# A change to a kernel

A Trainium2 kernel in raw Bass. Each change is traced through the code before it is run; then its result is given, and at the end why.

## The inputs

From the reference program:

~~~python
kernel_name = 'mk_xattn_seq_d2_seqx_r4_d86a6b'
~~~

The reference program's inputs, by name, type and shape:

~~~text
x: float32 [16, 512, 256]
ctx_1024: float32 [16, 64, 256]
itok_BxS_0_255: int32 [16, 512]
L0_xattn_gamma_q: float32 [256]
L0_xattn_gamma_kv: float32 [256]
L0_xattn_Wq: float32 [256, 256]
L0_xattn_Wk: float32 [256, 256]
L0_xattn_Wv: float32 [256, 256]
L0_xattn_Wo: float32 [256, 256]
L1_xattn_Wq: float32 [256, 256]
L1_xattn_bq: float32 [256]
L1_xattn_Wk: float32 [256, 256]
L1_xattn_bk: float32 [256]
L1_xattn_Wv: float32 [256, 256]
L1_xattn_bv: float32 [256]
L1_xattn_Wf: float32 [256, 256]
L1_xattn_bf: float32 [256]
L1_xattn_ln_gamma: float32 [256]
L1_xattn_ln_beta: float32 [256]
~~~

## The kernel

This version passes the check below. Parts that the changes do not touch are left out, as marked.

~~~python
import concourse.bass as bass
from concourse import mybir
from contextlib import ExitStack
B, T, D, K, H = 16, 512, 256, 64, 16
HD = D // H
P = 128
DC = D // P
TT = T // P
SHIFTS = 3
HPH = H // DC
EPS_RMS = 1.1920929e-07
EPS_DEN = 1e-06
LN_EPS = 1e-05
CT = B * K // P
RING = 3
C_ID, C_SEL, C_POS, C_EPS, C_END = 0, 128, 224, 225, 226
CENTRE, UP, DOWN = range(SHIFTS)
def xattn_pair(nc: bass.Bass, xT, ctx, ctxT, idx, vectors, wq0T, wk0T, wv0T, wo0T,
               wq1, wk1, wv1, wf1, bf1, ln_g, ln_b, consts, out):
    f32 = mybir.dt.float32
    f32r = mybir.dt.float32r
    i32 = mybir.dt.int32
    ALU = mybir.AluOpType
    ACT = mybir.ActivationFunctionType
    AX = mybir.AxisListType
    es = ExitStack()
    with es:
        def sb(name, shape, dt=f32):
            return es.enter_context(nc.sbuf_tensor(name, shape, dt))
        def sem(name):
            return es.enter_context(nc.semaphore(name))
# ... lines 32 to 86 left out
        def rows(t):
            return t.rearrange("p a b -> p (a b)").rearrange("p (t d) -> p t d", d=D)
# ... lines 89 to 94 left out
        wkv = vfd[:, 0:4, :].rearrange("p (m c) d -> p m c d", m=2)
        raw = {n: vfd[:, 2 * i:2 * i + 2, :] for i, n in enumerate(("k0", "v0", "k1", "v1", "q0", "o0", "q1"))}
        warm = sb("warm", [P, 1])
        cms = sb("cms", [P, CT])
        cmean = sb("cmean", [P, CT])
        crs = sb("crs", [P, CT])
        ps = es.enter_context(nc.psum_tensor("ps", [P, 8, 512], f32))
# ... lines 102 to 125 left out
        nmax_ready, ex_ready, rsum_ready, enf_ready = map(sem, (
            "nmax_ready", "ex_ready", "rsum_ready", "enf_ready"))
        eT_mm, eT_ready, z_mm = map(sem, ("eT_mm", "eT_ready", "z_mm"))
        stats_ready, parts_ready, gap_ready, mean_ready, var_ready, rstd_ready, nbias_ready = map(sem, (
            "stats_ready", "parts_ready", "gap_ready", "mean_ready", "var_ready", "rstd_ready", "nbias_ready"))
        twice_ready = sem("twice_ready")
        kvs_zero = [sem(f"kvs_zero_{r}") for r in range(2)]
        kvs_in = [sem(f"kvs_in_{r}") for r in range(2)]
        zn_ready, zg_ready, zo_ready, out_done = map(sem, ("zn_ready", "zg_ready", "zo_ready", "out_done"))
        half_vg, half_prod, half_add, half_sum, half_turn, half_oh, half_ol, half_xp_mm, half_xp, half_xph, half_xpl = map(sem, (
            "half_vg", "half_prod", "half_add", "half_sum", "half_turn", "half_oh", "half_ol", "half_xp_mm", "half_xp", "half_xph", "half_xpl"))
        half_q1_mm, half_q1, half_scT, half_scT_cp, half_sc, half_nmax, half_ex, half_rsum, half_enf, half_eT_mm, half_eT, half_z = map(sem, (
            "half_q1_mm", "half_q1", "half_scT", "half_scT_cp", "half_sc", "half_nmax", "half_ex", "half_rsum", "half_enf", "half_eT_mm", "half_eT", "half_z"))
        fin_stats, fin_sums, fin_gap, fin_mean, fin_var, fin_pow, fin_centred, fin_rows, fin_out = map(sem, (
            "fin_stats", "fin_sums", "fin_gap", "fin_mean", "fin_var", "fin_pow", "fin_centred", "fin_rows", "fin_out"))
        def out_rows(j, at=0, cols=D):
            at += (j % 2) * D
            return ps[:, 6 + j // 2, at:at + cols]
        def tile_pair(t, u):
            return t[:, 2 * u:2 * u + 2, :].rearrange("p h k -> p (h k)")
        block = es.enter_context(nc.Block())
        def steps(step):
            for s in range(1, B + 1):
                e, a, f, b, n = (i if 0 <= i < B else None for i in (s, s - 1, s - 2, s - 3, s - 4))
                step(e, a, f, b, n)
        def f32_view(t):
            return t.bitcast(f32)
        LAST = B - 1
        OLD = B - 2
        HALF_UP, HALF_DOWN, HALF_CENTRE, HALF_TURN = (1, 0), (5, 1), (4, 5), (4, 5)
        OLD_Q1, OLD_SC = (2, 3), 2
        HALF_Q1, HALF_SC, HALF_ET, HALF_OUT = ((0, 4), (1, 5)), (0, 1), (0, 1), ((4, 6), (5, 7))
        OLD_OUT = (3, 0)
        FIN_ORDER = ((1, 0), (1, 1), (0, 0), (0, 1))
        def half_rows(h):
            return slice(2 * h * P, (2 * h + 2) * P)
        def half_bank(bank):
            return ps[:, bank, :].rearrange("p (c t) -> p c t", c=DC)
        def half_out(h, i, at=0, cols=D):
            return ps[:, HALF_OUT[h][i], at:at + cols]
        def old_out(j, at=0, cols=D):
            at += (j % 2) * D
            return ps[:, OLD_OUT[j // 2], at:at + cols]
        def half_scores(h):
            return ps[:, HALF_SC[h], P:2 * P].rearrange("p (i n) -> p i n", n=K)
        def half_exps(h):
            return ps[:, HALF_SC[h], 0:P].rearrange("p (i n) -> p i n", n=K)
        old_scores = ps[:, OLD_SC, 2 * P:4 * P].rearrange("p (j n) -> p j n", n=K)
        old_exps_rows = ps[:, OLD_SC, 0:2 * P].rearrange("p (j n) -> p j n", n=K)
        nmax_last, ssum_last, rsum_last = (sb(n, [P, TT]) for n in ("nmax_last", "ssum_last", "rsum_last"))
        scT_last = sb("scT_last", [P, 2, P])
        eT_last = sb("eT_last", [P, 2, P])
        enf_last = sb("enf_last", [P, TT, K])
        fin_gap_t, fin_sum_t, fin_nsum_t, fin_nmean_t, fin_gsq_t, fin_var_t, fin_rstd_t = (sb(n, [P, 2, TT]) for n in (
            "fin_gap_t", "fin_sum_t", "fin_nsum_t", "fin_nmean_t", "fin_gsq_t", "fin_var_t", "fin_rstd_t"))
        fin_stats_t = sb("fin_stats_t", [P, 2, TT, 6])
        q1T_last, xpT_last = (bufs[:, n, :].rearrange("p (c t) -> p c t", c=DC) for n in (0, 3))
        fin_rows_t = [bufs[:, n, :].rearrange("p (j d) -> p j d", j=TT) for n in (4, 1)]
        K1_BANKS = (2, 3, 6, 7)
        KV_BANKS = (6, 7, 4, 0, 4, 5, 2, 3)
        V1_BANKS = (4, 5, 2, 3)
        VF_BANKS = (4, 5, 4, 5)
        Q0_BANKS = (1, 5)
        TURN_BANKS = (3, 2)
        O0_BANKS = (3, 2)
# ... lines 191 to 194 left out
        def _(sp):
            def weight(dst, src, done):
                sp.dma_start(dst, src.rearrange("(c p) e -> p c e", p=P)).then_inc(done, 16)
            def context_columns(n):
                cols = slice(n * 512, (n + 1) * 512)
                sp.dma_start(ctxT_sb[:, :, cols], ctxT[:, cols].rearrange("(c p) n -> p c n", p=P)).then_inc(ctxT_in[n], 16)
            def context_rows(n):
                sp.dma_start(ctx_sb[:, 4 * n:4 * n + 4, :],
                             ctx[n * 512:(n + 1) * 512, :].rearrange("(t p) d -> p t d", p=P)).then_inc(ctx_in[n], 16)
            def load(i):
                sp.dma_start(x_ring[:, i % RING, :, :], xT[i].rearrange("(c p) t -> p c t", p=P)).then_inc(x_in, 16)
                sp.dma_start(idx_ring[:, i % RING, :], idx[i].partition_broadcast(P)).then_inc(idx_in, 16)
            def cross(t):
                sp.wait_ge(kv_hi_done, 2 * t + 2)
                sp.wait_ge(kv_lo_done, 2 * t + 2)
                sp.dma_start(f32_view(kv0[K:P, 2 * t, :, :]), f32_view(crossing[t][0:K, :, :])).then_inc(kv_in[t], 16)
                sp.dma_start(f32_view(kv0[0:K, 2 * t + 1, :, :]), f32_view(crossing[t][K:P, :, :])).then_inc(kv_in[t], 16)
# ... lines 212 to 221 left out
            def final_rows(group):
                sp.wait_ge(vf_copied, 2 * group + 2)
                for half in range(2):
                    for odd in range(2):
                        sp.dma_start(vfd[half * K:(half + 1) * K, 8 * group + odd:8 * group + 8:2, :],
                                     vfn[odd * K:(odd + 1) * K, 4 * group:4 * group + 4, :]).then_inc(vfd_in, 16)
# ... lines 228 to 276 left out
            steps(step)
            for k, (m, h) in enumerate(FIN_ORDER):
                sp.wait_ge(fin_rows, k + 1)
                sp.dma_start(out[OLD + m, 2 * h * P:(2 * h + 2) * P, :].rearrange("(j p) d -> p j d", p=P),
# ... lines 281 to 283 left out
        def _(pool):
            G = nc.gpsimd
            G.memset(minus_half[:, :], -0.5).then_inc(half_set, 1)
            def clear_shifted(r):
                G.tensor_scalar(kvs[r][:, :, :, :].rearrange("p a m d -> p (a m d)"), minus_half[:, 0:1].broadcast_to([P, 4 * D]),
                                0.5, None, ALU.add).then_inc(kvs_zero[r], 1)
            pool.wait_ge(half_set, 1)
            clear_shifted(0)
            def context_scale(n):
                tiles = slice(4 * n, 4 * n + 4)
                pool.wait_ge(cms_done, 4 * n + 4)
                G.tensor_scalar(cmean[:, tiles], cms[:, tiles], 1.0 / D, EPS_RMS, ALU.mult, ALU.add).then_inc(cmean_done, 1)
# ... lines 296 to 298 left out
            def split_x_lo(e):
                pool.wait_ge(xh_ready, 2 * e + 2)
                G.tensor_tensor(x_lo[:, :, :], x_ring[:, e % RING, :, :], f32_view(x_hi[:, :, :]), ALU.subtract).then_inc(xl_ready, 2)
# ... lines 302 to 307 left out
            def norm_factors(n):
                pool.wait_ge(stats_ready, n + 1)
                mean_e, m2_e, mean_o, m2_o = (stats[:, :, i] for i in (1, 2, 4, 5))
                G.tensor_tensor(mean_gap[:, :], mean_e, mean_o, ALU.subtract).then_inc(gap_ready, 1)
                G.tensor_tensor(m2_sum[:, :], m2_e, m2_o, ALU.add).then_inc(parts_ready, 1)
                pool.wait_ge(gap_ready, 2 * n + 1)
                G.tensor_tensor(gap_sq[:, :], mean_gap[:, :], mean_gap[:, :], ALU.mult).then_inc(gap_ready, 1)
                pool.wait_ge(parts_ready, n + 1)
                G.tensor_scalar(m2_part[:, :], m2_sum[:, :], 4.0 / D, 4.0 * LN_EPS, ALU.mult, ALU.add).then_inc(var_ready, 1)
                G.tensor_tensor(mean2[:, :], mean_e, mean_o, ALU.add).then_inc(mean_ready, 1)
                pool.wait_ge(gap_ready, 2 * n + 2)
                pool.wait_ge(var_ready, 2 * n + 1)
                G.tensor_tensor(var4[:, :], m2_part[:, :], gap_sq[:, :], ALU.add).then_inc(var_ready, 1)
                pool.wait_ge(mean_ready, 2 * n + 1)
                G.tensor_scalar(nmean2[:, :], mean2[:, :], -0.5, None, ALU.mult).then_inc(mean_ready, 1)
                pool.wait_ge(var_ready, 2 * n + 2)
                G.tensor_tensor(half_rstd[:, :], var4[:, :], minus_half[:, 0:TT], ALU.pow).then_inc(rstd_ready, 1)
                pool.wait_ge(rstd_ready, n + 1)
                pool.wait_ge(mean_ready, 2 * n + 2)
                G.tensor_tensor(nbias[:, :], nmean2[:, :], half_rstd[:, :], ALU.mult).then_inc(nbias_ready, 1)
            def scale_rows(n):
                pool.wait_ge(zn_ready, 2 * n + 2)
                if n == 0:
                    pool.wait_ge(ln_in, 16 * 2)
                    G.tensor_tensor(lng_twice[:, :], lng_row[:, :], lng_row[:, :], ALU.add).then_inc(twice_ready, 1)
                    pool.wait_ge(twice_ready, 1)
                else:
                    pool.wait_ge(out_done, 16 * n)
                G.tensor_tensor(zo, zn, lng_twice[:, :].unsqueeze(1).broadcast_to([P, TT, D]), ALU.mult).then_inc(zg_ready, 1)
                pool.wait_ge(zg_ready, n + 1)
                G.tensor_tensor(zo, zo, lnb_row[:, :].unsqueeze(1).broadcast_to([P, TT, D]), ALU.add).then_inc(zo_ready, 1)
            def write_rows(n):
                pool.wait_ge(zo_ready, n + 1)
                pool.dma_start(out[n].rearrange("(j p) d -> p j d", p=P), zo).then_inc(out_done, 16)
            def step(e, a, f, b, n):
                if n is not None:
                    norm_factors(n)
                    scale_rows(n)
                if e is not None and e > 1:
                    split_x_lo(e)
                if n is not None:
                    write_rows(n)
            steps(step)
            def old_remainder():
                for g in (1, 0):
                    pool.wait_ge(xph_ready, 2 * OLD + (2 - g))
                    G.tensor_tensor(xp_lo[:, g, :], xpT[:, g, :], f32_view(xp_hi[:, g, :]), ALU.subtract).then_inc(xpl_ready, 1)
            def final_power(k, m, cols):
                pool.wait_ge(fin_var, k + 1)
                G.tensor_tensor(fin_rstd_t[:, m, cols], fin_var_t[:, m, cols], minus_half[:, cols], ALU.pow).then_inc(fin_pow, 1)
            norm_factors(OLD - 1)
            old_remainder()
            scale_rows(OLD - 1)
            for k, (m, h) in enumerate(FIN_ORDER[:2]):
                final_power(k, m, slice(2 * h, 2 * h + 2))
            write_rows(OLD - 1)
            for k, (m, h) in enumerate(FIN_ORDER[2:]):
                final_power(2 + k, m, slice(2 * h, 2 * h + 2))
            pool.wait_ge(out_done, 16 * (B - 2))
        @block.tensor
        def _(pe):
            mm = nc.tensor.matmul
            def keys1(n, e):
                i = 2 * n + e
                for c in range(DC):
                    last = mm(ps[:, K1_BANKS[i], :], raw["k1"][:, c, e * P:(e + 1) * P], ctxT_sb[:, c, n * 512:(n + 1) * 512],
                              start=(c == 0), stop=(c == DC - 1))
                last.then_inc(k1_mm, 1)
            def product(o, hi, lo, m_hi, m_lo, start, stop, done=None):
                mm(o, hi, m_hi, start=start, stop=False)
                mm(o, lo, m_hi, start=False, stop=False)
                last = mm(o, hi, m_lo, start=False, stop=stop)
                if stop and done is not None:
                    last.then_inc(done, 1)
                return last
            def keys_values0(t):
                n, cols = t // 4, slice((t % 4) * P, (t % 4 + 1) * P)
                if t < 2:
                    for c in range(DC):
                        last = mm(ps[:, KV_BANKS[t], :].rearrange("p (m d) -> p m d", m=2), ctxT_sb[:, c, cols], wkv[:, :, c, :],
                                  start=(c == 0), stop=(c == DC - 1))
                    last.then_inc(kv_mm, 1)
                    return
                for c in range(DC):
                    product(ps[:, KV_BANKS[t], :], ct_hi[n][:, c, cols], ct_lo[n][:, c, cols],
                            wkv_hi[:, c, :, :].rearrange("p m d -> p (m d)"), wkv_lo[:, c, :, :].rearrange("p m d -> p (m d)"),
                            c == 0, c == DC - 1, kv_mm)
            def values1(n, e):
                cols = slice(e * P, (e + 1) * P)
                for c in range(DC):
                    product(ps[:, V1_BANKS[2 * n + e], :], v1_hi[:, c, cols], v1_lo[:, c, cols], ct_hi[n][:, c, :], ct_lo[n][:, c, :],
                            c == 0, c == DC - 1, v1_mm)
            def final_values(pair):
                for t in (2 * pair, 2 * pair + 1):
                    for c in range(DC):
                        last = mm(ps[:, VF_BANKS[pair], (t % 2) * D:(t % 2 + 1) * D], v1T[:, c, t * P:(t + 1) * P], wf_raw[:, c, :],
                                  start=(c == 0), stop=(c == DC - 1))
                last.then_inc(vf_mm, 1)
            def weight(name, c, e):
                return (t[name][:, c, e * P:(e + 1) * P] for t in (w_hi, w_lo))
            def shift_rows(i, s, m):
                return kv0[:, i, m, :] if s == CENTRE else kvs[i % 2][:, s - UP, m, :]
            def picked_keys(a, s, bank0):
                for g in range(DC):
                    i = mm(ps[:, bank0 + g, :], shift_rows(a, s, 0)[:, g * P:(g + 1) * P], onehot[:, a % 2, :], start=True, stop=True)
                i.then_inc(kg_mm, 1)
            def picked_values(f, s, bank0):
                for j in range(TT):
                    i = mm(ps[:, bank0 + j // 2, (j % 2) * D:(j % 2 + 1) * D], onehot[:, f % 2, j * P:(j + 1) * P],
                           shift_rows(f, s, 1),
                           start=True, stop=True)
                i.then_inc(vg_mm, 1)
# ... lines 420 to 426 left out
            def up_keys(a):
                pe.wait_ge(kvs_in[a % 2], 64 * (a // 2 + 1))
                picked_keys(a, UP, 6)
            def queries0(a, e):
                for c in range(DC):
                    product(ps[:, Q0_BANKS[e], :], *weight("q0", c, e), x_hi[:, c, :], x_lo[:, c, :], c == 0, c == DC - 1, q0_mm)
# ... lines 433 to 475 left out
            def step(e, a, f, b, n):
# ... lines 477 to 506 left out
                if n is not None:
# ... lines 508 to 510 left out
                    for u in range(2):
                        for h in range(2):
                            half = slice(h * K, (h + 1) * K)
                            i = mm(out_rows(2 * h + u), eT[half, u, :], vfd[half, n, :], start=False, stop=True, skip_group_check=True)
                    i.then_inc(z_mm, 1)
# ... lines 516 to 557 left out
                if a is not None:
                    if n is not None:
                        pe.wait_ge(zn_ready, 2 * n + 2)
                    if f == 0:
                        pe.wait_ge(k1_copied, 4)
# ... lines 563 to 581 left out
                if b is not None:
# ... lines 583 to 590 left out
                    else:
                        pe.wait_ge(zn_ready, 2 * n + 2)
                    for j in range(TT):
                        for c in range(DC):
# ... lines 595 to 605 left out
            def old_turn():
                pe.wait_ge(sum_ready, 2 * OLD + 2)
                for g in range(DC):
                    for j in range(TT):
                        i = nc.tensor.transpose(ps[:, TURN_BANKS[g], j * P:(j + 1) * P], att[:, 0, j, g * P:(g + 1) * P], ident)
                    i.then_inc(o_mm, 1)
            def last_weights():
                pe.wait_ge(s_cp, LAST + 1)
                for j in range(TT):
                    i = nc.tensor.transpose(ps[:, 0, j * P:(j + 1) * P], s_sb[:, j * P:(j + 1) * P], ident)
                i.then_inc(sT_mm, 1)
            def exps_transposed(n, bank):
                pe.wait_ge(enf_ready, n + 1)
                for pair in range(2):
                    i = nc.tensor.transpose(ps[:, bank, (2 + pair) * P:(3 + pair) * P], tile_pair(enf, pair), ident)
                i.then_inc(eT_mm, 1)
            def output(n, rows_out):
                pe.wait_ge(eT_ready, n + 1)
                for u in range(2):
                    for h in range(2):
                        half = slice(h * K, (h + 1) * K)
                        i = mm(rows_out(2 * h + u), eT[half, u, :], vfd[half, n, :], start=False, stop=True, skip_group_check=True)
                i.then_inc(z_mm, 1)
            def half_values(h, s, bank):
                for i in range(2):
                    j = 2 * h + i
                    t = mm(ps[:, bank, i * D:(i + 1) * D], onehot[:, LAST % 2, j * P:(j + 1) * P], shift_rows(LAST, s, 1),
                           start=True, stop=True)
                t.then_inc(half_vg, 1)
            def old_project():
                pe.wait_ge(oh_ready, 2 * OLD + 2)
                pe.wait_ge(ol_ready, 2 * OLD + 2)
                for i in (1, 0):
                    for c in range(DC):
                        product(ps[:, O0_BANKS[i], :], *weight("o0", c, i), o_hi[:, c, :], o_lo[:, c, :], c == 0, c == DC - 1, xp_mm)
            def old_queries(i):
                for c in (1, 0):
                    pe.wait_ge(xpl_ready, 2 * OLD + (2 - c))
                    product(ps[:, OLD_Q1[i], :], *weight("q1", c, i), xp_hi[:, c, :], xp_lo[:, c, :], c == 1, c == 0, q1_mm)
            def old_score():
                for c in range(DC):
                    pe.wait_ge(q1_ready, 2 * OLD + c + 1)
                    for h in range(2):
                        i = mm(ps[h * K:(h + 1) * K, OLD_SC, 0:2 * P], k1T[:, c, OLD * K:(OLD + 1) * K],
                               q1T[:, c, 2 * h * P:(2 * h + 2) * P], start=(c == 0), stop=(c == DC - 1))
                i.then_inc(scT_mm, 1)
            def old_back():
                pe.wait_ge(half_eT, 1)
                for j in range(TT):
                    for c in range(DC):
                        mm(old_out(j, c * P, P), xpT[:, c, j * P:(j + 1) * P], ident,
                           is_transpose=True, start=(j % 2 == 0 and c == 0), stop=False, skip_group_check=True)
            def old_score_rows():
                pe.wait_ge(scT_cp, OLD + 1)
                for u in range(2):
                    i = nc.tensor.transpose(ps[:, OLD_SC, (2 + u) * P:(3 + u) * P], scT[:, u * P:(u + 1) * P], ident)
                i.then_inc(sc_mm, 1)
            def half_transposes(h):
                pe.wait_ge(half_sum, h + 1)
                for g in range(DC):
                    for i in range(2):
                        t = nc.tensor.transpose(ps[:, HALF_TURN[h], (2 * g + i) * P:(2 * g + i + 1) * P],
                                                att[:, 0, 2 * h + i, g * P:(g + 1) * P], ident)
                t.then_inc(half_turn, 1)
            def half_project(h):
                pe.wait_ge(half_oh, h + 1)
                pe.wait_ge(half_ol, h + 1)
                for i in range(DC):
                    for c in range(DC):
                        product(ps[:, HALF_TURN[h], i * 2 * P:(i + 1) * 2 * P], *weight("o0", c, i),
                                o_hi[:, c, half_rows(h)], o_lo[:, c, half_rows(h)], c == 0, c == DC - 1, half_xp_mm)
            def half_queries(h):
                pe.wait_ge(half_xph, h + 1)
                pe.wait_ge(half_xpl, h + 1)
                for i in range(DC):
                    for c in range(DC):
                        product(ps[:, HALF_Q1[h][i], 0:2 * P], *weight("q1", c, i),
                                x_hi[:, c, half_rows(h)], x_lo[:, c, half_rows(h)], c == 0, c == DC - 1, half_q1_mm)
            def half_score(h):
                pe.wait_ge(half_q1, 2 * h + 2)
                for c in range(DC):
                    for i in range(2):
                        t = mm(ps[i * K:(i + 1) * K, HALF_SC[h], 0:P], k1T[:, c, LAST * K:(LAST + 1) * K],
                               q1T_last[:, c, (2 * h + i) * P:(2 * h + i + 1) * P], start=(c == 0), stop=(c == DC - 1))
                t.then_inc(half_scT, 1)
            def half_back(h):
                pe.wait_ge(zn_ready, 2 * (OLD - 1) + 2)
                for i in range(2):
                    for c in range(DC):
                        mm(half_out(h, i, c * P, P), xpT_last[:, c, (2 * h + i) * P:(2 * h + i + 1) * P], ident,
                           is_transpose=True, start=(c == 0), stop=False, skip_group_check=True)
            def half_score_rows(h):
                pe.wait_ge(half_scT_cp, h + 1)
                nc.tensor.transpose(ps[:, HALF_SC[h], P:2 * P], scT_last[:, h, :], ident).then_inc(half_sc, 1)
            def half_exps_transposed(h):
                pe.wait_ge(half_enf, h + 1)
                nc.tensor.transpose(ps[:, HALF_ET[h], 2 * P:3 * P], tile_pair(enf_last, h), ident).then_inc(half_eT_mm, 1)
            def half_output(h):
                pe.wait_ge(half_eT, h + 1)
                for i in range(2):
                    keys = slice(i * K, (i + 1) * K)
                    t = mm(half_out(h, i), eT_last[keys, h, :], vfd[keys, LAST, :], start=False, stop=True, skip_group_check=True)
                t.then_inc(half_z, 1)
            old_turn()
            last_weights()
            exps_transposed(OLD - 1, 4)
            half_values(0, UP, HALF_UP[0])
            half_values(0, DOWN, HALF_DOWN[0])
            output(OLD - 1, out_rows)
            half_values(0, CENTRE, HALF_CENTRE[0])
            old_project()
            pe.wait_ge(wn_ready, LAST + 1)
            half_values(1, UP, HALF_UP[1])
            pe.wait_ge(half_prod, 1)
            half_values(1, DOWN, HALF_DOWN[1])
            pe.wait_ge(half_add, 1)
            half_values(1, CENTRE, HALF_CENTRE[1])
            half_transposes(0)
            half_project(0)
            half_transposes(1)
            half_project(1)
            half_queries(0)
            half_queries(1)
            old_queries(0)
            half_score(0)
            half_score_rows(0)
            old_queries(1)
            half_score(1)
            half_score_rows(1)
            half_back(0)
            half_back(1)
            old_score()
            half_exps_transposed(0)
            old_score_rows()
            half_exps_transposed(1)
            half_output(0)
            half_output(1)
            old_back()
            exps_transposed(OLD, OLD_SC)
            output(OLD, old_out)
        @block.scalar
        def _(act):
            A = nc.scalar.activation
            act.dma_start(raw["k1"], wk1.rearrange("(c p) e -> p c e", p=P)).then_inc(wk1_in, 16)
            act.dma_start(vec[:, :, :], vectors).then_inc(vec_in, 16)
            act.dma_start(raw["v0"], wv0T.rearrange("(c p) e -> p c e", p=P)).then_inc(wkv_in, 16)
            act.dma_start(raw["q0"], wq0T.rearrange("(c p) e -> p c e", p=P)).then_inc(wq0_in, 16)
            act.wait_ge(half_set, 1)
            A(warm[:, :], minus_half[:, 0:1], ACT.Gelu)
            def split_context(n):
                act.wait_ge(ctxT_in[n], 16)
                A(ct_hi[n][:, :, :], ctxT_sb[:, :, n * 512:(n + 1) * 512], ACT.Copy).then_inc(ct_hi_ready, 1)
            def context_squares(n):
                act.wait_ge(ctx_in[n], 16)
                for t in range(4 * n, 4 * n + 4):
                    if t:
                        act.wait_ge(cms_done, t)
                    A(scT[:, :], ctx_sb[:, t, :], ACT.Square, accum_out=cms[:, t:t + 1]).then_inc(cms_done, 1)
            def copy_keys1(n, e):
                act.wait_ge(k1_mm, 2 * n + e + 1)
                if n == 0 and e == 0:
                    act.wait_ge(vec_in, 16)
                A(k1T[:, e, n * 512:(n + 1) * 512], ps[:, K1_BANKS[2 * n + e], :], ACT.Gelu,
                  bias=vec[:, 3, e:e + 1]).then_inc(k1_copied, 1)
            def copy_values1(n, e):
                act.wait_ge(v1_mm, 2 * n + e + 1)
                A(v1T[:, e, n * 512:(n + 1) * 512], ps[:, V1_BANKS[2 * n + e], :], ACT.Gelu,
                  bias=vec[:, 4, e:e + 1]).then_inc(v1_copied, 1)
            def round_keys_values(t):
                act.wait_ge(kv_mm, t + 1)
                act.wait_ge(crs_done, t // 4 + 1)
# ... lines 777 to 782 left out
                for odd, dst in ((0, kv0[0:K, 2 * t, :, :]), (1, crossing[t][K:P, :, :])):
                    half = slice(odd * K, (odd + 1) * K)
                    A(dst.rearrange("p m d -> p (m d)"), ps[half, KV_BANKS[t], :], ACT.Identity,
                      bias=0.0, scale=crs[half, t:t + 1]).then_inc(kv_hi_done, 1)
            def split_x_hi(e):
                act.wait_ge(x_in, 16 * e + 16)
                if e > 0:
                    act.wait_ge(q0_mm, 2 * e)
                A(x_hi[:, :, :], x_ring[:, e % RING, :, :], ACT.Copy).then_inc(xh_ready, 2)
            def copy_q0(a, g):
                act.wait_ge(q0_mm, 2 * a + g + 1)
                A(q0[:, g, :], ps[:, Q0_BANKS[g], :], ACT.Copy).then_inc(q0_cp, 1)
            def square_x(a):
                if a > 0:
                    act.wait_ge(s_mm, a)
                A(xsq, x_ring[:, a % RING, :, :], ACT.Square).then_inc(xsq_ready, 1)
# ... lines 799 to 817 left out
            def step(e, a, f, b, n):
                def normalise(tiles):
                    act.wait_ge(nbias_ready, n + 1)
                    if n > 0:
                        act.wait_ge(zg_ready, n)
                    for j in tiles:
                        i = A(zn[:, j, :], out_rows(j), ACT.Identity,
                              bias=nbias[:, j:j + 1], scale=half_rstd[:, j:j + 1])
                    i.then_inc(zn_ready, 1)
                if n is not None:
                    act.wait_ge(nmax_ready, n + 1)
                    for j in range(TT):
                        A(ex[:, j, :], sc_rows[:, j, :], ACT.Exp, bias=nmax[:, j:j + 1],
                          accum_out=ssum[:, j:j + 1]).then_inc(ex_ready, 1)
                if f is not None:
# ... lines 833 to 877 left out
            steps(step)
            def table(function):
                A(warm[:, :], minus_half[:, 0:1], function)
            def exps(n, rows_in, rows_out):
                act.wait_ge(nmax_ready, n + 1)
                for j in range(TT):
                    A(rows_out[:, j, :], rows_in[:, j, :], ACT.Exp, bias=nmax[:, j:j + 1],
                      accum_out=ssum[:, j:j + 1]).then_inc(ex_ready, 1)
            def old_round():
                for g in range(DC):
                    act.wait_ge(o_mm, 2 * OLD + g + 1)
                    A(o_hi[:, g, :], ps[:, TURN_BANKS[g], :], ACT.Copy).then_inc(oh_ready, 1)
            def last_sums():
                act.wait_ge(s_mm, LAST + 1)
                A(s_sb[:, :], ps[:, 0, :], ACT.Relu, bias=den_eps).then_inc(s_cp, 1)
            def last_squares():
                act.wait_ge(sT_mm, LAST + 1)
                by_row = w.rearrange("p s j h -> p j s h")
                A(by_row, by_row, ACT.Square).then_inc(w_ready, 1)
            def copy_exps(n, bank):
                act.wait_ge(eT_mm, n + 1)
                A(eT[:, :, :].rearrange("p a t -> p (a t)"), ps[:, bank, 2 * P:4 * P], ACT.Copy).then_inc(eT_ready, 1)
            def normalise_rows(n):
                act.wait_ge(nbias_ready, n + 1)
                act.wait_ge(zg_ready, n)
                for j in range(TT):
                    i = A(zn[:, j, :], out_rows(j), ACT.Identity, bias=nbias[:, j:j + 1], scale=half_rstd[:, j:j + 1])
                i.then_inc(zn_ready, 2)
            def old_round_queries():
                for g in (1, 0):
                    act.wait_ge(xp_ready, 2 * OLD + (2 - g))
                    A(xp_hi[:, g, :], xpT[:, g, :], ACT.Copy).then_inc(xph_ready, 1)
            def old_gelu():
                for i in range(DC):
                    act.wait_ge(q1_mm, 2 * OLD + i + 1)
                    A(q1T[:, i, :], ps[:, OLD_Q1[i], :], ACT.Gelu, bias=vec[:, 2, i:i + 1]).then_inc(q1_ready, 1)
            def old_scores_copy():
                act.wait_ge(scT_mm, OLD + 1)
                A(scT[:, :], ps[:, OLD_SC, 0:2 * P], ACT.Copy).then_inc(scT_cp, 1)
            def half_round(h):
                act.wait_ge(half_turn, h + 1)
                act.wait_ge(xp_mm, 2 * OLD + 2)
                A(o_hi[:, :, half_rows(h)], half_bank(HALF_TURN[h]), ACT.Copy).then_inc(half_oh, 1)
            def half_round_queries(h):
                act.wait_ge(half_xp, h + 1)
                A(x_hi[:, :, half_rows(h)], xpT_last[:, :, half_rows(h)], ACT.Copy).then_inc(half_xph, 1)
            def half_gelu(h):
                for e in range(DC):
                    act.wait_ge(half_q1_mm, 2 * h + e + 1)
                    A(q1T_last[:, e, half_rows(h)], ps[:, HALF_Q1[h][e], 0:2 * P], ACT.Gelu, bias=vec[:, 2, e:e + 1]).then_inc(half_q1, 1)
            def half_scores_copy(h):
                act.wait_ge(half_scT, h + 1)
                A(scT_last[:, h, :], ps[:, HALF_SC[h], 0:P], ACT.Copy).then_inc(half_scT_cp, 1)
            def half_exp(h):
                act.wait_ge(half_nmax, h + 1)
                for i in range(2):
                    j = 2 * h + i
                    A(half_exps(h)[:, i, :], half_scores(h)[:, i, :], ACT.Exp, bias=nmax_last[:, j:j + 1],
                      accum_out=ssum_last[:, j:j + 1]).then_inc(half_ex, 1)
            def half_copy_exps(h):
                act.wait_ge(half_eT_mm, h + 1)
                A(eT_last[:, h, :], ps[:, HALF_ET[h], 2 * P:3 * P], ACT.Copy).then_inc(half_eT, 1)
            exps(OLD - 1, sc_rows, ex)
            last_sums()
            old_round()
            last_squares()
            copy_exps(OLD - 1, 4)
            table(ACT.Gelu)
            half_round(0)
            half_round(1)
            half_round_queries(0)
            normalise_rows(OLD - 1)
            half_round_queries(1)
            old_round_queries()
            half_gelu(0)
            half_gelu(1)
            half_scores_copy(0)
            old_gelu()
            table(ACT.Exp)
            half_scores_copy(1)
            half_exp(0)
            half_exp(1)
            old_scores_copy()
            half_copy_exps(0)
            half_copy_exps(1)
            exps(OLD, old_scores, old_exps_rows)
            copy_exps(OLD, OLD_SC)
        @block.vector
        def _(dve):
            V = nc.vector
            def context_remainder(n):
                dve.wait_ge(ct_hi_ready, n + 1)
                V.tensor_tensor(ct_lo[n][:, :, :], ctxT_sb[:, :, n * 512:(n + 1) * 512], f32_view(ct_hi[n][:, :, :]),
                                ALU.subtract).then_inc(ct_lo_ready, 1)
            def keys_values_remainder(t):
                dve.wait_ge(kv_hi_done, 2 * t + 2)
                for odd, hi, dst in ((0, kv0[0:K, 2 * t, :, :], crossing[t][0:K, :, :]),
                                     (1, crossing[t][K:P, :, :], kv0[K:P, 2 * t + 1, :, :])):
                    half = slice(odd * K, (odd + 1) * K)
                    V.scalar_tensor_tensor(dst.rearrange("p m d -> p (m d)"), ps[half, KV_BANKS[t], :], crs[half, t:t + 1],
                                           f32_view(hi).rearrange("p m d -> p (m d)"), ALU.mult, ALU.subtract).then_inc(kv_lo_done, 1)
            dve.wait_ge(vec_in, 16)
            dve.wait_ge(wkv_in, 16 * 2)
            for m in range(2):
                for c in range(DC):
                    V.tensor_scalar(wkv[:, m, c, :], wkv[:, m, c, :], vec[:, 1, c:c + 1], None, ALU.mult).then_inc(wkv_folded, 1)
            context_remainder(0)
            dve.wait_ge(wkv_folded, 4)
            for c in range(DC):
                V.tensor_copy(wkv_hi[:, c, :, :], wkv[:, :, c, :]).then_inc(wkv_hi_ready, 1)
            for c in range(DC):
                dve.wait_ge(wkv_hi_ready, c + 1)
                V.tensor_tensor(wkv_lo[:, c, :, :], wkv[:, :, c, :], f32_view(wkv_hi[:, c, :, :]), ALU.subtract).then_inc(wkv_ready, 1)
            dve.wait_ge(wq0_in, 16)
            for c in range(DC):
                V.tensor_scalar(w_hi["q0"][:, c, :], raw["q0"][:, c, :], vec[:, 0, c:c + 1], None, ALU.mult).then_inc(wq0_hi_ready, 1)
            for c in range(DC):
                dve.wait_ge(wq0_hi_ready, c + 1)
# ... lines 996 to 998 left out
            def copy_final_values(pair):
                tiles = slice(2 * pair, 2 * pair + 2)
                dve.wait_ge(vf_mm, pair + 1)
                if pair == 0:
# ... lines 1003 to 1005 left out
            def build_onehot(a):
                dve.wait_ge(idx_in, 16 * a + 16)
                if a > 1:
                    dve.wait_ge(vg_mm, 3 * (a - 1))
                V.tensor_scalar(onehot[:, a % 2, :], idx_ring[:, a % RING, :], pos, None, ALU.is_equal).then_inc(onehot_ready, 1)
# ... lines 1011 to 1017 left out
            def picked(bank0):
                return ps[:, bank0:bank0 + 2, :]
            def att_flat(i):
                return att[:, i, :, :].rearrange("p (a j) d -> p a (j d)", a=2)
            def attend(f, i, s, bank0, dst):
                dve.wait_ge(vg_mm, 3 * f + i + 1)
                V.tensor_tensor(dst.rearrange("p a (h d) -> p (a h) d", d=HD),
                                picked(bank0).rearrange("p a (h d) -> p (a h) d", d=HD),
                                wn[:, s, :, :].rearrange("p j h -> p (j h)").unsqueeze(2).broadcast_to([P, TT * H, HD]),
                                ALU.mult).then_inc(att_ready, 1)
# ... lines 1028 to 1043 left out
            def step(e, a, f, b, n):
# ... lines 1045 to 1097 left out
                if f == 0:
                    dve.wait_ge(w1_in, 16 * 2)
                    for t in range(2, 6):
                        dve.wait_ge(kv_in[t], 32)
                    for i, name in enumerate(("o0", "q1")):
                        V.tensor_copy(w_hi[name][:, :, :], raw[name]).then_inc(w1_hi_ready, 1)
                        dve.wait_ge(w1_hi_ready, i + 1)
# ... lines 1105 to 1117 left out
            def old_sum():
                dve.wait_ge(att_ready, 3 * OLD + 3)
                dve.wait_ge(sum_ready, 2 * OLD + 1)
                V.tensor_tensor(att_flat(0), picked(2), att_flat(1), ALU.add).then_inc(sum_ready, 1)
            def old_exps(n, exps_of):
                dve.wait_ge(ex_ready, TT * (n + 1))
                V.reciprocal(rsum[:, :], ssum[:, :]).then_inc(rsum_ready, 1)
                dve.wait_ge(rsum_ready, n + 1)
                dve.wait_ge(eT_mm, n)
                V.tensor_tensor(enf[:, :, :], exps_of, rsum[:, :].unsqueeze(2).broadcast_to([P, TT, K]), ALU.mult).then_inc(enf_ready, 1)
            def old_remainder(g):
                dve.wait_ge(oh_ready, 2 * OLD + g + 1)
                V.tensor_tensor(o_lo[:, g, :], ps[:, TURN_BANKS[g], :], f32_view(o_hi[:, g, :]), ALU.subtract).then_inc(ol_ready, 1)
# ... lines 1131 to 1139 left out
            def half_attend(h, k, s, bank, dst):
                dve.wait_ge(half_vg, 3 * h + k + 1)
                V.tensor_tensor(dst.rearrange("p (x d) -> p x d", d=HD), ps[:, bank, :].rearrange("p (x d) -> p x d", d=HD),
                                wn[:, s, 2 * h:2 * h + 2, :].rearrange("p j h -> p (j h)").unsqueeze(2).broadcast_to([P, 2 * H, HD]),
                                ALU.mult).then_inc(half_prod, 1)
            def half_first(h):
                dve.wait_ge(wn_ready, LAST + 1)
                dve.wait_ge(o_mm, 2 * OLD + 2)
                half_attend(h, 0, UP, HALF_UP[h], att_flat(0)[:, h, :])
            def half_second(h):
                half_attend(h, 1, DOWN, HALF_DOWN[h], ps[:, HALF_DOWN[h], :])
                dve.wait_ge(half_prod, 3 * h + 2)
                V.tensor_tensor(att_flat(1)[:, h, :], ps[:, HALF_DOWN[h], :], att_flat(0)[:, h, :], ALU.add).then_inc(half_add, 1)
            def half_third(h):
                half_attend(h, 2, CENTRE, HALF_CENTRE[h], ps[:, HALF_CENTRE[h], :])
                dve.wait_ge(half_prod, 3 * h + 3)
                dve.wait_ge(half_add, h + 1)
                V.tensor_tensor(att_flat(0)[:, h, :], ps[:, HALF_CENTRE[h], :], att_flat(1)[:, h, :], ALU.add).then_inc(half_sum, 1)
            def older_stats(n):
                dve.wait_ge(z_mm, n + 1)
                for j in range(TT):
                    i = V.bn_stats(stats[:, j, :], out_rows(j))
                i.then_inc(stats_ready, 1)
            def old_residual(g):
                dve.wait_ge(xp_mm, 2 * OLD + (2 - g))
                V.tensor_tensor(xpT[:, g, :], ps[:, O0_BANKS[g], :], x_ring[:, OLD % RING, g, :], ALU.add).then_inc(xp_ready, 1)
            def half_remainder(h):
                dve.wait_ge(half_oh, h + 1)
                V.tensor_tensor(o_lo[:, :, half_rows(h)], half_bank(HALF_TURN[h]), f32_view(o_hi[:, :, half_rows(h)]),
                                ALU.subtract).then_inc(half_ol, 1)
            def half_residual(h):
                dve.wait_ge(half_xp_mm, 2 * h + 2)
                V.tensor_tensor(xpT_last[:, :, half_rows(h)], half_bank(HALF_TURN[h]), x_ring[:, LAST % RING, :, half_rows(h)],
                                ALU.add).then_inc(half_xp, 1)
            def half_query_remainder(h):
                dve.wait_ge(half_xph, h + 1)
                V.tensor_tensor(x_lo[:, :, half_rows(h)], xpT_last[:, :, half_rows(h)], f32_view(x_hi[:, :, half_rows(h)]),
                                ALU.subtract).then_inc(half_xpl, 1)
            def old_maxima():
                dve.wait_ge(sc_mm, OLD + 1)
                V.tensor_reduce(nmax[:, :], old_scores, AX.X, ALU.max, negate=True).then_inc(nmax_ready, 1)
            def half_maxima(h):
                dve.wait_ge(half_sc, h + 1)
                V.tensor_reduce(nmax_last[:, 2 * h:2 * h + 2], half_scores(h), AX.X, ALU.max, negate=True).then_inc(half_nmax, 1)
            def half_exp_weights(h):
                cols = slice(2 * h, 2 * h + 2)
                dve.wait_ge(half_ex, 2 * h + 2)
                V.reciprocal(rsum_last[:, cols], ssum_last[:, cols]).then_inc(half_rsum, 1)
                dve.wait_ge(half_rsum, h + 1)
                V.tensor_tensor(enf_last[:, cols, :], half_exps(h), rsum_last[:, cols].unsqueeze(2).broadcast_to([P, 2, K]),
                                ALU.mult).then_inc(half_enf, 1)
            def final_stats(m, h):
                if m == 0:
                    dve.wait_ge(z_mm, OLD + 1)
                else:
                    dve.wait_ge(half_z, h + 1)
                for i in range(2):
                    last = V.bn_stats(fin_stats_t[:, m, 2 * h + i, :], old_out(2 * h + i) if m == 0 else half_out(h, i))
                last.then_inc(fin_stats, 1)
            def final_parts(k, m, h):
                cols = slice(2 * h, 2 * h + 2)
                mean_e, m2_e, mean_o, m2_o = (fin_stats_t[:, m, cols, i] for i in (1, 2, 4, 5))
                gap, total, nsum, nmean, gsq, var = (t[:, m, cols] for t in (fin_gap_t, fin_sum_t, fin_nsum_t, fin_nmean_t, fin_gsq_t, fin_var_t))
                dve.wait_ge(fin_stats, k + 1)
                V.tensor_tensor(gap, mean_e, mean_o, ALU.subtract).then_inc(fin_gap, 1)
                V.scalar_tensor_tensor(total, m2_e, D * LN_EPS, m2_o, ALU.add, ALU.add).then_inc(fin_sums, 1)
                V.scalar_tensor_tensor(nsum, mean_e, -1.0, mean_o, ALU.mult, ALU.subtract).then_inc(fin_sums, 1)
                dve.wait_ge(fin_gap, 2 * k + 1)
                V.scalar_tensor_tensor(gsq, gap, 0.25, gap, ALU.mult, ALU.mult).then_inc(fin_gap, 1)
                dve.wait_ge(fin_sums, 2 * k + 2)
                V.tensor_scalar(nmean, nsum, 0.5, None, ALU.mult).then_inc(fin_mean, 1)
                dve.wait_ge(fin_gap, 2 * k + 2)
                V.scalar_tensor_tensor(var, total, 1.0 / D, gsq, ALU.mult, ALU.add).then_inc(fin_var, 1)
            def final_centred(k, m, h):
                dve.wait_ge(fin_mean, k + 1)
                if k == 0:
                    dve.wait_ge(ln_in, 16 * 2)
                for i in range(2):
                    j = 2 * h + i
                    last = V.scalar_tensor_tensor(fin_rows_t[m][:, j, :], old_out(j) if m == 0 else half_out(h, i),
                                                  fin_nmean_t[:, m, j:j + 1], lng_row[:, :], ALU.add, ALU.mult)
                last.then_inc(fin_centred, 1)
            def final_scaled(k, m, h):
                dve.wait_ge(fin_pow, k + 1)
                dve.wait_ge(fin_centred, k + 1)
                for i in range(2):
                    j = 2 * h + i
                    last = V.scalar_tensor_tensor(fin_rows_t[m][:, j, :], fin_rows_t[m][:, j, :], fin_rstd_t[:, m, j:j + 1],
                                                  lnb_row[:, :], ALU.mult, ALU.add)
                last.then_inc(fin_rows, 1)
            old_sum()
            old_exps(OLD - 1, ex)
            old_remainder(0)
            old_remainder(1)
            last_weights()
            half_first(0)
            half_second(0)
            half_third(0)
            half_first(1)
            half_second(1)
            half_remainder(0)
            half_third(1)
            half_residual(0)
            half_remainder(1)
            half_query_remainder(0)
            older_stats(OLD - 1)
            half_residual(1)
            half_query_remainder(1)
            old_residual(1)
            old_residual(0)
            half_maxima(0)
            half_maxima(1)
            half_exp_weights(0)
            half_exp_weights(1)
            old_maxima()
            for h in range(2):
                final_stats(1, h)
                final_parts(h, 1, h)
                final_centred(h, 1, h)
            old_exps(OLD, old_exps_rows)
            for h in range(2):
                final_scaled(h, 1, h)
            for h in range(2):
                final_stats(0, h)
                final_parts(2 + h, 0, h)
                final_centred(2 + h, 0, h)
            for h in range(2):
                final_scaled(2 + h, 0, h)
def shape_constants():
    import numpy as np
    c = np.zeros((P, C_END), np.float32)
    r = np.arange(P)
    c[r, C_ID + r] = 1.0
    for g in range(DC):
        c[r, C_SEL + 32 * g + HPH * g + r // HD] = 1.0
    c[:, C_SEL + 64] = 16.0 * EPS_DEN / D
    c[:, C_POS] = r % K
    c[96, C_EPS] = 16.0 * EPS_DEN * EPS_RMS
    return c
def kernel(**inputs):
    import numpy as np
    import concourse.bacc as bacc
    from concourse.bass_utils import run_bass_kernel_spmd
    a = {k: np.asarray(v) for k, v in inputs.items()}
    ctx = a["ctx_1024"].reshape(B * K, D)
    arrays = {
        "xT": a["x"].transpose(0, 2, 1), "ctx": ctx, "ctxT": ctx.T, "idx": a["itok_BxS_0_255"],
        "vectors": np.stack([a[n].reshape(DC, P).T for n in ("L0_xattn_gamma_q", "L0_xattn_gamma_kv", "L1_xattn_bq",
                                                             "L1_xattn_bk", "L1_xattn_bv")], axis=1),
        "wq0T": a["L0_xattn_Wq"].T, "wk0T": a["L0_xattn_Wk"].T, "wv0T": a["L0_xattn_Wv"].T, "wo0T": a["L0_xattn_Wo"].T,
        "wq1": a["L1_xattn_Wq"], "wk1": a["L1_xattn_Wk"], "wv1": a["L1_xattn_Wv"],
        "wf1": a["L1_xattn_Wf"], "bf1": a["L1_xattn_bf"],
        "ln_g": a["L1_xattn_ln_gamma"], "ln_b": a["L1_xattn_ln_beta"],
        "consts": shape_constants(),
    }
    arrays = {k: np.ascontiguousarray(v) for k, v in arrays.items()}
    nc = bacc.Bacc("TRN2", target_bir_lowering=False, num_devices=1)
    args = [nc.dram_tensor(k, v.shape, mybir.dt.from_np(v.dtype), kind="ExternalInput").ap() for k, v in arrays.items()]
    args.append(nc.dram_tensor("out", (B, T, D), mybir.dt.float32, kind="ExternalOutput").ap())
# ... lines 1299 to 1302 left out
~~~

## The check

Each version is built for the chip and then run in the instruction-level simulator with its race detector on. The run must end, and the outputs must be finite and agree with the reference within bounds. A version can fail by a data race, a semaphore race, a deadlock, NaN or inf, wrong values, a read of memory that it has not written, or a refusal by the build. The simulator fills memory that was never written with NaN and refuses most reads of bytes that still belong to an earlier tile.

## Change 1, to the kernel above

~~~diff
--- before.py
+++ after.py
@@ -154,9 +154,9 @@
         OLD = B - 2
         HALF_UP, HALF_DOWN, HALF_CENTRE, HALF_TURN = (1, 0), (5, 1), (4, 5), (4, 5)
         OLD_Q1, OLD_SC = (2, 3), 2
-        HALF_Q1, HALF_SC, HALF_ET, HALF_OUT = ((0, 4), (1, 5)), (0, 1), (0, 1), ((4, 6), (5, 7))
-        OLD_OUT = (3, 0)
-        FIN_ORDER = ((1, 0), (1, 1), (0, 0), (0, 1))
+        HALF_Q1, HALF_SC, HALF_ET, HALF_OUT = ((0, 4), (1, 5)), (0, 1), (0, 1), ((4, 3), (5, 2))
+        OLD_OUT = (6, 7)
+        FIN_ORDER = ((0, 0), (0, 1), (1, 0), (1, 1))
         def half_rows(h):
             return slice(2 * h * P, (2 * h + 2) * P)
         def half_bank(bank):
@@ -355,14 +355,12 @@
             def final_power(k, m, cols):
                 pool.wait_ge(fin_var, k + 1)
                 G.tensor_tensor(fin_rstd_t[:, m, cols], fin_var_t[:, m, cols], minus_half[:, cols], ALU.pow).then_inc(fin_pow, 1)
+            old_remainder()
             norm_factors(OLD - 1)
-            old_remainder()
             scale_rows(OLD - 1)
-            for k, (m, h) in enumerate(FIN_ORDER[:2]):
+            write_rows(OLD - 1)
+            for k, (m, h) in enumerate(FIN_ORDER):
                 final_power(k, m, slice(2 * h, 2 * h + 2))
-            write_rows(OLD - 1)
-            for k, (m, h) in enumerate(FIN_ORDER[2:]):
-                final_power(2 + k, m, slice(2 * h, 2 * h + 2))
             pool.wait_ge(out_done, 16 * (B - 2))
         @block.tensor
         def _(pe):
@@ -650,7 +648,7 @@
                                q1T[:, c, 2 * h * P:(2 * h + 2) * P], start=(c == 0), stop=(c == DC - 1))
                 i.then_inc(scT_mm, 1)
             def old_back():
-                pe.wait_ge(half_eT, 1)
+                pe.wait_ge(zn_ready, 2 * (OLD - 1) + 2)
                 for j in range(TT):
                     for c in range(DC):
                         mm(old_out(j, c * P, P), xpT[:, c, j * P:(j + 1) * P], ident,
@@ -689,7 +687,6 @@
                                q1T_last[:, c, (2 * h + i) * P:(2 * h + i + 1) * P], start=(c == 0), stop=(c == DC - 1))
                 t.then_inc(half_scT, 1)
             def half_back(h):
-                pe.wait_ge(zn_ready, 2 * (OLD - 1) + 2)
                 for i in range(2):
                     for c in range(DC):
                         mm(half_out(h, i, c * P, P), xpT_last[:, c, (2 * h + i) * P:(2 * h + i + 1) * P], ident,
@@ -722,27 +719,27 @@
             half_values(1, CENTRE, HALF_CENTRE[1])
             half_transposes(0)
             half_project(0)
+            old_queries(0)
             half_transposes(1)
+            old_queries(1)
             half_project(1)
             half_queries(0)
+            old_score()
+            half_score(0)
             half_queries(1)
-            old_queries(0)
-            half_score(0)
+            old_score_rows()
             half_score_rows(0)
-            old_queries(1)
+            half_back(0)
+            old_back()
             half_score(1)
             half_score_rows(1)
-            half_back(0)
+            exps_transposed(OLD, OLD_SC)
+            half_exps_transposed(0)
+            output(OLD, old_out)
+            half_output(0)
             half_back(1)
-            old_score()
-            half_exps_transposed(0)
-            old_score_rows()
             half_exps_transposed(1)
-            half_output(0)
             half_output(1)
-            old_back()
-            exps_transposed(OLD, OLD_SC)
-            output(OLD, old_out)
         @block.scalar
         def _(act):
             A = nc.scalar.activation
@@ -944,24 +941,24 @@
             copy_exps(OLD - 1, 4)
             table(ACT.Gelu)
             half_round(0)
+            old_round_queries()
+            half_round_queries(0)
             half_round(1)
-            half_round_queries(0)
+            old_gelu()
+            half_gelu(0)
+            half_round_queries(1)
+            old_scores_copy()
+            half_scores_copy(0)
+            half_gelu(1)
+            table(ACT.Exp)
             normalise_rows(OLD - 1)
-            half_round_queries(1)
-            old_round_queries()
-            half_gelu(0)
-            half_gelu(1)
-            half_scores_copy(0)
-            old_gelu()
-            table(ACT.Exp)
+            exps(OLD, old_scores, old_exps_rows)
+            half_exp(0)
             half_scores_copy(1)
-            half_exp(0)
             half_exp(1)
-            old_scores_copy()
+            copy_exps(OLD, OLD_SC)
             half_copy_exps(0)
             half_copy_exps(1)
-            exps(OLD, old_scores, old_exps_rows)
-            copy_exps(OLD, OLD_SC)
         @block.vector
         def _(dve):
             V = nc.vector
@@ -1235,36 +1232,38 @@
             half_first(0)
             half_second(0)
             half_third(0)
+            old_residual(1)
+            old_residual(0)
             half_first(1)
+            half_remainder(0)
             half_second(1)
-            half_remainder(0)
             half_third(1)
             half_residual(0)
+            older_stats(OLD - 1)
+            half_query_remainder(0)
             half_remainder(1)
-            half_query_remainder(0)
-            older_stats(OLD - 1)
             half_residual(1)
             half_query_remainder(1)
-            old_residual(1)
-            old_residual(0)
+            old_maxima()
             half_maxima(0)
+            old_exps(OLD, old_exps_rows)
+            half_exp_weights(0)
             half_maxima(1)
-            half_exp_weights(0)
-            half_exp_weights(1)
-            old_maxima()
-            for h in range(2):
-                final_stats(1, h)
-                final_parts(h, 1, h)
-                final_centred(h, 1, h)
-            old_exps(OLD, old_exps_rows)
-            for h in range(2):
-                final_scaled(h, 1, h)
             for h in range(2):
                 final_stats(0, h)
-                final_parts(2 + h, 0, h)
-                final_centred(2 + h, 0, h)
-            for h in range(2):
-                final_scaled(2 + h, 0, h)
+                final_parts(h, 0, h)
+                final_centred(h, 0, h)
+            half_exp_weights(1)
+            final_scaled(0, 0, 0)
+            final_stats(1, 0)
+            final_parts(2, 1, 0)
+            final_centred(2, 1, 0)
+            final_scaled(1, 0, 1)
+            final_stats(1, 1)
+            final_parts(3, 1, 1)
+            final_centred(3, 1, 1)
+            final_scaled(2, 1, 0)
+            final_scaled(3, 1, 1)
 def shape_constants():
     import numpy as np
     c = np.zeros((P, C_END), np.float32)
~~~

### Trace

1. Hunks, in order.
 - Constants: HALF_OUT moves to banks (4,3) and (5,2), OLD_OUT to (6,7); FIN_ORDER puts m=0 first.
 - Pool: `old_remainder()` precedes `norm_factors(13)`; `write_rows(13)` precedes all four `final_power` calls.
 - PE: the zn_ready wait moves from `half_back` to `old_back`, and the half_eT wait of `old_back` goes. The tail is reordered.
 - ACT: the tail is reordered; `normalise_rows` follows `half_gelu(1)`.
 - DVE: `old_residual` moves up, and m=0 is finished before m=1.
 Here OLD=14 and LAST=15.

2. New output banks, old item. `old_back` starts writing 6 and 7, which hold item 13's rows. Their readers are `older_stats(13)` on DVE and `normalise_rows(13)` on ACT. The wait is `pe.wait_ge(zn_ready, 2 * (OLD - 1) + 2)` = 28; `normalise_rows` adds 2 to the 26 of items 0 to 12, on its last activation. It waits nbias_ready 14, which follows stats_ready 14, so DVE's read is done too. The removed half_eT wait guarded old banks 3 and 0, which are no longer targets. No conflict on 6 and 7.

3. `half_back(0)` writes banks 4 and 3 with no wait of its own. Who last read them? Bank 4 is HALF_Q1[0][1], read by `half_gelu(0)`; PE has passed `pe.wait_ge(half_q1, 2 * h + 2)` = 2 in `half_score(0)`. Bank 3 is OLD_Q1[1], read by `old_gelu`; `old_score` waits q1_ready 30. xpT_last half 0 comes from `half_residual(0)`, reached through half_xp, half_xph and the wait in `half_queries(0)`. All three are ordered by PE program position.

4. `half_back(1)` writes 5 and 2. Bank 5 was read by `half_gelu(1)`; half_q1 4 is waited in `half_score(1)`. Bank 2 held old scores, exponentials and the transposed weights. DVE's read of `old_exps_rows` ends before enf_ready 15, which `exps_transposed(OLD, OLD_SC)` waits; ACT's `copy_exps` ends before eT_ready 15, which `output(OLD, old_out)` waits. Both stand before `half_back(1)` on PE. Moving `half_back(1)` behind `output` is what makes bank 2 usable.

5. Early `old_queries`. Bank 2 (i=0) was last read by `old_residual(1)`, bank 3 by `old_residual(0)`. The loop `for c in (1, 0)` waits xpl_ready 29 then 30. Pool's 29 needs xph_ready 29, then xp_ready 29, which is the first residual. So bank 2 is free at 29, and bank 3 at 30. xpT, xp_hi and xp_lo of item 13 were read by PE before `old_project`, whose xp_mm starts the chain, since matmuls complete in program order. Safe.

6. Does the early part deadlock? DVE `old_residual` waits xp_mm 29 and 30; `old_project` needs oh_ready and ol_ready 30, produced earlier. PE then does UP(1), DOWN(1) behind half_prod 1, CENTRE(1) behind half_add 1: all from half 0 on DVE, already past. `half_transposes(0)` gives half_turn 1; ACT `half_round(0)` gives half_oh 1; DVE `half_remainder(0)` gives half_ol 1. `half_project(0)` runs; ACT `old_round_queries` and Pool feed `old_queries(0)`. DVE second(1), third(1) give half_sum 2, so `half_transposes(1)` runs, then `old_queries(1)`.
 ACT `half_round_queries(0)` waits half_xp 1, which `half_residual(0)` posts from half_xp_mm 2. ACT `half_round(1)` gives half_oh 2, DVE gives half_ol 2, and `half_project(1)` runs. No cycle so far.

7. Middle part. `half_queries(0)` needs half_xph 1 and half_xpl 1; both exist. ACT `old_gelu`, `half_gelu(0)` release `old_score` and `half_score(0)`. `half_round_queries(1)` and `half_query_remainder(1)` release `half_queries(1)`, which `half_gelu(1)` consumes. `old_scores_copy` gives scT_cp 15, so `old_score_rows` gives sc_mm 15; `old_maxima` gives nmax_ready 15. `half_score_rows(0)` and `half_maxima(0)` follow.
 Could `old_back` block the score chain behind zn_ready? DVE issued `older_stats` before `half_query_remainder(0)`, and Pool's preceding `old_remainder` waits only xph_ready, so norm_factors completes and ACT posts zn_ready 28. That closes the question.

8. Last part. ACT `exps(OLD)` posts ex_ready 60, so DVE makes enf 15. `half_exp(0)` has half_nmax 1. ACT `half_scores_copy(1)` needs half_scT 2 from `half_score(1)`, which depends only on half_gelu(1). Then half_sc 2, `half_maxima(1)`, `half_exp(1)`. `exps_transposed(OLD)` releases `copy_exps`; `half_exps_transposed(0)` releases `half_copy_exps(0)`. DVE then waits z_mm 15 before `half_exp_weights(1)`; PE's `output(OLD)` precedes `half_exps_transposed(1)`, so half_enf 2 is not needed for it. half_eT 2 and half_z 2 end it. The run terminates.

9. Bank collisions at the end. DVE reads 6 and 7 while PE writes 4, 3, 5, 2, 1. `final_stats(1, 0)` waits half_z 1 and reads 4 and 3; half 1 uses 5 and 2, after half_z 2. Bank 0's transpose waits half_enf 1, bank 1's half_enf 2; ACT's exponentials there precede those. Distinct or ordered.

10. Final counts. fin_stats, fin_var, fin_pow and fin_rows all go in FIN_ORDER: k=0 (0,0), 1 (0,1), 2 (1,0), 3 (1,1). `final_scaled(1, 0, 1)` after `final_centred(2, 1, 0)` waits fin_centred 2, already 3; harmless. SP's stores wait fin_rows k+1, matching. Pool's final wait is 16*14, matching writes 0 to 13.

11. Reused SBUF: nmax, ssum, enf, eT. `exps(OLD)` writes ssum after ACT waited eT_mm 14, past the earlier reciprocal. `old_exps` waits eT_mm 14 before enf. `copy_exps(OLD)` waits eT_mm 15, a later PE instruction than `output(13)`. x_hi and x_lo halves keep their waits. Ordered.

12. `fin_rows_t[0]` is bufs 4. Formerly its first write came after a fin_pow wait, hence after Pool's `scale_rows(13)` read zn; now `final_centred(0, 0, 0)` comes before any such wait. If zn were in bufs 4, this would race. The lines defining bufs and zn (within 32 to 86) are left out. The printed lines show no such aliasing, so this remains a residual doubt rather than a finding.

13. Weighing. No printed line gives a cycle, an unordered bank or a wrong count. The riskiest new access is `half_back(1)` into bank 2, closed by `pe.wait_ge(eT_ready, n + 1)` in `output`. The remaining exposure is the earlier write of bufs 4, which would be a data race. The forecast is a pass.

Verdict before the run: it passes the check (chance of passing: 77 in 100).

### Result

The version passed the check.

## Why change 1 passed

A near version deadlocked:

~~~text
DeadlockException: Deadlock detected!
simulate(): machine quiescent with 54 timeline(s) still parked — deadlock:
  core 0 I-2826: parked on SemWait { wait: SyncWait { sync_type: semaphore, id: 183, ant_name: Some("enf_ready"), wait_mode: sem_ge_imm, wait_value: Some(15), wait_reg: None }, receive_overhead_ns: 29 }
  core 0 I-319: parked on SemWait { wait: SyncWait { sync_type: semaphore, id: 233, ant_name: Some("fin_rows"), wait_mode: sem_ge_imm, wait_value: Some(1), wait_reg: None }, receive_overhead_ns: 0 }
[cut]
~~~

From that version to this one:

~~~diff
--- before.py
+++ after.py
@@ -721,19 +721,19 @@
             half_project(0)
             old_queries(0)
+            half_transposes(1)
             old_queries(1)
-            half_transposes(1)
+            half_project(1)
             half_queries(0)
-            half_project(1)
             old_score()
             half_score(0)
+            half_queries(1)
             old_score_rows()
             half_score_rows(0)
-            half_queries(1)
             half_back(0)
             old_back()
+            half_score(1)
+            half_score_rows(1)
             exps_transposed(OLD, OLD_SC)
             half_exps_transposed(0)
-            half_score(1)
-            half_score_rows(1)
             output(OLD, old_out)
             half_output(0)
@@ -943,6 +943,6 @@
             half_round(0)
             old_round_queries()
+            half_round_queries(0)
             half_round(1)
-            half_round_queries(0)
             old_gelu()
             half_gelu(0)
@@ -950,7 +950,7 @@
             old_scores_copy()
             half_scores_copy(0)
-            normalise_rows(OLD - 1)
             half_gelu(1)
             table(ACT.Exp)
+            normalise_rows(OLD - 1)
             exps(OLD, old_scores, old_exps_rows)
             half_exp(0)
@@ -1236,18 +1236,18 @@
             old_residual(0)
             half_first(1)
+            half_remainder(0)
             half_second(1)
-            half_remainder(0)
             half_third(1)
+            half_residual(0)
             older_stats(OLD - 1)
-            half_residual(0)
+            half_query_remainder(0)
             half_remainder(1)
-            half_query_remainder(0)
             half_residual(1)
             half_query_remainder(1)
             old_maxima()
             half_maxima(0)
-            half_maxima(1)
             old_exps(OLD, old_exps_rows)
             half_exp_weights(0)
+            half_maxima(1)
             for h in range(2):
                 final_stats(0, h)
~~~

The change could most easily break where PE and DVE each hold work that the other's next item needs. In this version PE calls `half_score_rows(1)` before `exps_transposed(OLD, OLD_SC)`, and DVE calls `old_exps(OLD, old_exps_rows)` before `half_maxima(1)`.

The near version had both pairs the other way round. PE's `exps_transposed` waits `pe.wait_ge(enf_ready, n + 1)`, 15 for OLD = 14. Only `old_exps(OLD, ...)` raises that count to 15, and on DVE it stood behind `half_maxima(1)`, which waits half_sc 2. Only `half_score_rows(1)` raises half_sc to 2, and on PE it stood behind `exps_transposed`. That closes a cycle.

The message shows I-2826 parked on enf_ready 15, and I-319 parked on fin_rows 1, the first final store. The DVE entry is cut, so its park on half_sc 2 is likely, from the code.

Either move alone opens this cycle (not run). With the PE move, ACT's `half_scores_copy(1)` needs nothing from DVE later than `old_maxima` and `half_maxima(0)`, through `exps(OLD)` and `half_exp(0)`, and both precede `half_maxima(1)`. With the DVE move, `old_exps` and `half_exp_weights(0)` run first.

The rule comes from the code: each engine's program is in order, so a wait also delays every later increment there.

On a chip. No chip run of this version is shown, and a pass in the simulator leaves that open.

The trace in hindsight. The forecast was right. Step 8 decided it by running the tail to half_z 2. It does not name the DVE order of `old_exps` before `half_maxima(1)`, nor the PE order of `half_score_rows(1)` before `exps_transposed`, so the cycle was passed over rather than closed.

One step has false words. Step 8: "from half_score(1), which depends only on half_gelu(1)". On PE it also stands behind the waits of `old_score_rows` (scT_cp 15), `half_score_rows(0)` (half_scT_cp 1) and `old_back` (zn_ready 28).

Step 2's 26 from items 0 to 12 rests on left-out normalise calls. Step 12 rests on the left-out zn and bufs lines. The pass settles its doubt in the simulator only: no race was reported on bufs 4.

To carry over. When tail calls are reordered on several in-order engines, take each wait, find the call that posts its value, and check that nothing before that call on its own engine waits for something placed after the first wait.
